# A change to a kernel

A Trainium2 kernel in raw Bass. Each change is traced through the code before it is run; then its result is given, and at the end why.

## The inputs

From the reference program:

~~~python
kernel_name = 'mk_seq_preln_d1_jaxref_r4_f75eec'
_drawn_inputs = setup_inputs
def setup_inputs(seed: int=0):
    np.random.seed(seed)
    _w = jnp.asarray
    def _L0_attn_setup():
        import jax, jax.numpy as jnp
        import numpy as np
        D_IN = 256
        D_OUT = 256
        key = jax.random.key(seed)
        kx, kq, kk, kv = jax.random.split(key, 4)
        x = jax.random.normal(kx, (4, 512, D_IN), dtype=jnp.float32)
        s = 1.0 / np.sqrt(D_IN)
        Wq = jax.random.uniform(kq, (D_IN, D_OUT), jnp.float32, -s, s)
        Wk = jax.random.uniform(kk, (D_IN, D_OUT), jnp.float32, -s, s)
        Wv = jax.random.uniform(kv, (D_IN, D_OUT), jnp.float32, -s, s)
        return {'x': x, 'Wq': Wq, 'Wk': Wk, 'Wv': Wv}
    _L0_attn_in = _L0_attn_setup()
    def _L0_ffn_setup():
        import jax, jax.numpy as jnp
        import numpy as np
        B, S, H = (2, 512, 256)
        E_ROUTED = 8
        TOP_K = 2
        I = 512
        key = jax.random.key(seed)
        ks = jax.random.split(key, 9)
        s = 0.02
        return {'x': jax.random.normal(ks[0], (B, S, H), dtype=jnp.float32), 'shared_gate': jax.random.normal(ks[1], (I, H), dtype=jnp.float32) * s, 'shared_up': jax.random.normal(ks[2], (I, H), dtype=jnp.float32) * s, 'shared_down': jax.random.normal(ks[3], (H, I), dtype=jnp.float32) * s, 'gate_w': jax.random.normal(ks[4], (E_ROUTED, H, I), dtype=jnp.float32) * s, 'up_w': jax.random.normal(ks[5], (E_ROUTED, H, I), dtype=jnp.float32) * s, 'down_w': jax.random.normal(ks[6], (E_ROUTED, I, H), dtype=jnp.float32) * s, 'router_w': jax.random.normal(ks[7], (E_ROUTED, H), dtype=jnp.float32) * s, 'routing_bias': jnp.zeros((E_ROUTED,), dtype=jnp.float32)}
    _L0_ffn_in = _L0_ffn_setup()
    _d = {'L0_attn_x': _L0_attn_in['x'], 'L0_attn_Wq': _L0_attn_in['Wq'], 'L0_attn_Wk': _L0_attn_in['Wk'], 'L0_attn_Wv': _L0_attn_in['Wv'], 'L0_ffn_shared_gate': _L0_ffn_in['shared_gate'], 'L0_ffn_shared_up': _L0_ffn_in['shared_up'], 'L0_ffn_shared_down': _L0_ffn_in['shared_down'], 'L0_ffn_gate_w': _L0_ffn_in['gate_w'], 'L0_ffn_up_w': _L0_ffn_in['up_w'], 'L0_ffn_down_w': _L0_ffn_in['down_w'], 'L0_ffn_router_w': _L0_ffn_in['router_w'], 'L0_ffn_routing_bias': _L0_ffn_in['routing_bias']}
    _x0 = _d['L0_attn_x']
    _d['L0_attn_x'] = jax.random.normal(jax.random.fold_in(jax.random.key(seed), 1), (8, 512, 256), dtype=_x0.dtype)
    del _x0
    return _d
def setup_inputs(seed=0):
    import zlib
    import numpy as np
    out = dict(_drawn_inputs(seed))
    spreads = {'L0_ffn_routing_bias': (0.0, 0.8)}
    factors = {'L0_ffn_gate_w': 3.398,
     'L0_ffn_up_w': 3.355,
     'L0_ffn_down_w': 3.355,
     'L0_ffn_router_w': 3.923,
     'L0_ffn_shared_gate': 2.858,
     'L0_ffn_shared_up': 2.692,
     'L0_ffn_shared_down': 2.703}
    for name, (base, spread) in spreads.items():
        noise = np.random.default_rng([zlib.crc32(name.encode()), seed]).standard_normal(out[name].shape)
        drawn = base * np.exp(spread * noise) if base else spread * noise
        out[name] = jnp.asarray(drawn.astype(out[name].dtype))
    for name, factor in factors.items():
        out[name] = (out[name] * factor).astype(out[name].dtype)
    return out
~~~

## The kernel

This version passes the check below. Parts that the changes do not touch are left out, as marked.

~~~python
from contextlib import ExitStack
import concourse.bass as bass
from concourse import mybir
F32 = mybir.dt.float32
F16 = mybir.dt.float16
U8 = mybir.dt.uint8
BF16 = mybir.dt.bfloat16
I32 = mybir.dt.int32
ALU = mybir.AluOpType
ACT = mybir.ActivationFunctionType
X = mybir.AxisListType.X
ds = bass.ds
P = 128
B, S, D = 8, 512, 256
T = B * S
E, TOPK, I = 8, 2, 512
NB = S // P
KD = D // P
KI = I // P
NP = NB * (NB + 1) // 2
TT = 256
HP = P // 2
UNITS = (TOPK * T - E) // HP + E
PAIRS = (TOPK * T // HP - 3 * E) // 4
HALVES = E - 1
QUADS = (TOPK * T // HP - 7 * E) // 8
MORE = PAIRS - 2 * QUADS
EARLY = 2 * (QUADS - 1)
SINGLES = (UNITS - 4 * PAIRS - HALVES) // 2
TAB = PAIRS + SINGLES + HALVES
EPS = 1e-5
WS = 16.0
NEG = -1e30
FAR = float(1 << 20)
MAT = KD * I
# ... lines 36 to 41 stand in the diff
RW = 2 * D + 2 * (1 + E)
RC = RW // 2
SHARED = T // TT
GROUPS = PAIRS // 2
FILL = 3
FIRST_ADDS = (("pair", 0), ("single", 0), ("single", 1), ("pair", 1), ("single", 2), ("single", 3), ("single", 4),
              ("pair", 2))
FIRST_SINGLES, FIRST_HALF = 6, 2
assert UNITS == 4 * PAIRS + 2 * SINGLES + HALVES and PAIRS % 2 == 0
def group_adds(i):
    return (("pair", 2 * i - 1), ("half", i - FIRST_HALF - 1), ("single", i + 3), ("pair", 2 * i))
def added():
    total, after = 0, {}
    for kind, n in [*FIRST_ADDS, *(a for i in range(2, GROUPS) for a in group_adds(i)), ("pair", PAIRS - 1)]:
        if 0 <= n < dict(pair=PAIRS, single=SINGLES, half=HALVES)[kind]:
            total += 32 if kind == "pair" else 16
            after[kind, n] = total
# ... lines 59 to 70 left out
def wait(eng, sem, value):
    if isinstance(value, int) and value <= 0:
        return
    eng.wait_ge(sem, value)
# ... lines 75 to 80 left out
    def __init__(self, eng, sem, per, run, k=0):
        self.eng, self.sem, self.per, self.run, self.k = eng, sem, per, run, k
# ... lines 83 to 89 left out
def build(nc, x, wq_t, wk_t, wv, w_all, router, bias, out):
    with ExitStack() as ctx:
        ctx.enter_context(nc.allow_low_precision(reason="sums of whole numbers below 2^24, written as int32"))
        def sb(name, width, dt):
            return ctx.enter_context(nc.sbuf_tensor(name, [P, width], dt))
        def sem(name):
            return ctx.enter_context(nc.semaphore(name))
        rows = nc.dram_tensor("rows", [ROWS, RC], I32, kind="Internal").ap()
        w = sb("w", (E + 1) * 2 * WJ, F16)
        x1 = sb("x1", B * NB * D, F32)
        wm = sb("wm", 2 * KD * D, F16)
        wvs = sb("wvs", 2 * KD * D, F16)
        rw = sb("rw", 2 * KD * E, F16)
        biases = sb("biases", NB * E, F32)
        nmr2 = sb("nmr2", NB, F32)
        xn32 = sb("xn32", NB * D, F32)
        xnrow = sb("xnrow", 2 * NB * D, F16)
        tt = sb("tt", 2 * KD * S, F16)
        v = sb("v", 2 * NB * D, F16)
        xnt = sb("xnt", 2 * KD * S, F16)
        p32 = sb("p32", 2 * S, F32)
        phl = sb("phl", 4 * S, F16)
        ptr = sb("ptr", 2 * NP * P, F16)
        xrow = [sb(f"xrow{k}", NB * RW, F16) for k in range(2)]
        xn2t = sb("xn2t", 2 * KD * S, F16)
# ... lines 115 to 120 stand in the diff
        ones = sb("ones", P, F16)
        halves = sb("halves", NB, F32)
        eidx = sb("eidx", E, F32)
        base = sb("base", NB * E, F32)
        tokidx = sb("tokidx", B * NB, I32)
        stats = sb("stats", NB * 6, F32)
        mv = [sb(f"mv{k}", NB * 2, F32) for k in range(2)]
        ve = [sb(f"ve{k}", NB, F32) for k in range(2)]
        rstd = [sb(f"rstd{k}", NB, F32) for k in range(2)]
        nmr = sb("nmr", NB, F32)
        mx = sb("mx", NB, F32)
        nm = sb("nm", NB, F32)
        sums = sb("sums", NB, F32)
        s16 = sb("s16", NB, F32)
        rs = sb("rs", NB, F32)
        z = sb("z", NB * E, F32)
        ez = sb("ez", NB * E, F32)
        pr = sb("pr", NB * E, F32)
        pr2 = sb("pr2", NB * E, F32)
        mx8 = sb("mx8", NB * E, F32)
        ix8 = sb("ix8", NB * E, mybir.dt.uint32)
        idxf = sb("idxf", TOPK * NB, F32)
        one_hot = sb("one_hot", TOPK * NB * E, F32)
        wv_ = sb("wv_", NB * E, F32)
        den = sb("den", NB, F32)
        rden = sb("rden", NB, F32)
        mask = sb("mask", NB * E, F16)
        msum = sb("msum", E, F32)
        cum = sb("cum", E, F32)
        cumh = sb("cumh", E, F16)
        pos = sb("pos", NB * E, F32)
        pm = sb("pm", TOPK * NB * E, F32)
        sidx = sb("sidx", TOPK * NB, I32)
        start_tab = sb("start_tab", TAB + 2, I32)
        w_tab = sb("w_tab", TAB + 2, I32)
        tneg = sb("tneg", TAB, F32)
# ... lines 157 to 163 stand in the diff
        xt = xn2t
        xs_t = ptr
        th_s = xn32
        h_s = xnrow
        ht = v
        ysb = (p32, phl[:, :].bitcast(F32))
        aux = wm[:, 0:16 * (1 + E)].bitcast(I32)
        aux_s = wm[:, 16 * (1 + E):24 * (1 + E)].bitcast(I32)
        ysb_s = tt[:, :].bitcast(F32)
        tabs = phl[:, :].bitcast(F32)
        tio, oh, ot = (tabs[:, i * PAIRS * E:(i + 1) * PAIRS * E] for i in range(3))
        tf = tabs[:, 3 * PAIRS * E:3 * PAIRS * E + 16 * E]
        ti = tabs[:, 3 * PAIRS * E + 16 * E:3 * PAIRS * E + 21 * E].bitcast(I32)
        tsum = tabs[:, 3 * PAIRS * E + 21 * E:3 * PAIRS * E + 21 * E + 2 * PAIRS]
        xh = x1[:, 0:4 * P].bitcast(F16)
        aux_h = x1[:, 4 * P:4 * P + 2 * (1 + E)].bitcast(I32)
        yh = x1[:, 8 * P:8 * P + 2 * D]
        th_h = th_s[:, 512:768]
        h_h = h_s[:, 1024:1536]
        bank = [ctx.enter_context(nc.psum_tensor(f"bank{i}", [P, 512], F32)) for i in range(8)]
        G, U, Y = [bank[0], bank[2]], [bank[1], bank[3]], bank[4]
        PT0, PT1, PT2 = bank[5], bank[6], bank[7]
        GS, US, YS = bank[6], bank[7], bank[5]
        T_BANK, V_BANK, S_BANK, PV_BANK = (PT0, PT1), (U[0], U[1]), (G[1], PT0, PT1, PT2), (G[0], PT2)
        c_rdy = sem("c_rdy")
        c_dve = sem("c_dve")
        c_pad = sem("c_pad")
        small_in = sem("small_in")
        x_in = [sem(f"x_in{b}") for b in range(B)]
        qk_in = sem("qk_in")
        wv_in = sem("wv_in")
# ... lines 195 to 201 stand in the diff
        ln1, ln2 = sem("ln1"), sem("ln2")
        shift1, shift2 = sem("shift1"), sem("shift2")
        rstd1_rdy, rstd2_rdy = sem("rstd1_rdy"), sem("rstd2_rdy")
        xn_put = sem("xn_put")
        xn2_put = sem("xn2_put")
        xn0_dve, xn0_mm, xn0_hi, xn0_lo = sem("xn0_dve"), sem("xn0_mm"), sem("xn0_hi"), sem("xn0_lo")
        xn_hi, xn2_hi = sem("xn_hi"), sem("xn2_hi")
        xn_lo = sem("xn_lo")
        xn2_lo = sem("xn2_lo")
        idx_put = sem("idx_put")
        id_part, id_rdy = sem("id_part"), sem("id_rdy")
        x7_mm, x7_hi, x7_lo = sem("x7_mm"), sem("x7_hi"), sem("x7_lo")
        xnt_in = sem("xnt_in")
        xn2t_in = [sem("xn2t_in0"), sem("xn2t_in1")]
        t_mm, t_hi, t_lo = sem("t_mm"), sem("t_hi"), sem("t_lo")
        v_mm, v_hi, v_lo = sem("v_mm"), sem("v_hi"), sem("v_lo")
        s_mm = sem("s_mm")
# ... lines 219 to 251 left out
        sp_past, pool_past, dve_past, act_past = (sem(f"{n}_past") for n in ("sp", "pool", "dve", "act"))
# ... lines 253 to 270 left out
        def xn2t_of(b):
            return xnt if b == B - 1 else (xn2t, xn2t_odd)[b % 2]
        def xnt_of(b):
            return xn2t_odd if b == 1 else xnt
        XN_BANK = (PT1, PT2)
        xnt4 = xnt[:, :].rearrange("p (n c r) -> p n c r", n=NB, r=P)
        def bank3(o):
            return o[:, :].rearrange("p (n r) -> p n r", r=P)
        def h_of_tile(t):
            return h_odd if isinstance(t, int) and t < SHARED and t % 2 else h
        def prefix_bank(r):
            return (Y, NB * E) if r == 0 else (PT1, 0) if r == B - 1 else (G[1], 0)
        def sidx_of(r):
            return stats[:, 0:TOPK * NB].bitcast(I32) if r == B - 1 else sidx[:, :]
        last_ident = xnrow[:, 0:2 * P].bitcast(F32)
        def y_part(ring, a):
            c = (ring % 2 * 2 + a) * D
# ... lines 288 to 293 stand in the diff
            at_ = part * WJ + off
            if isinstance(j, int):
                return w[:, j * (2 * WJ) + at_:j * (2 * WJ) + at_ + n]
            return w[:, :].bitcast(U8)[:, ds(j * (4 * WJ) + 2 * at_, 2 * n)].bitcast(F16)
        PASSES = ((0, 0), (0, 1), (1, 0))
        block = ctx.enter_context(nc.Block())
        @block.sync
        def _(sp):
            def x_load(b):
# ... lines 303 to 314 stand in the diff
                if b != 1:
                    wait(sp, s_mm, NB * (1 if b == 2 else b))
                sp.wait_ge(xn_lo, b)
                sp.dma_start_transpose(xnt_of(b)[:, :].rearrange("p (n r) -> p n r", r=P),
                                       xnrow[:, :]).then_inc(xnt_in, 16)
            def xn2_transpose(b, h2):
                if b < 0:
                    return
                dst = xn2t_of(b)
                if h2 == 0:
                    wait(sp, gu_mm, 4 * b - 4)
                sp.wait_ge(xn2_lo, 2 * b + h2 + 1)
                for n in (2 * h2, 2 * h2 + 1):
                    sp.dma_start_transpose(
                        dst[:, n * 4 * P:(n + 1) * 4 * P].rearrange("p (c r) -> p c r", r=P),
                        xrow[b % 2][:, n * RW:n * RW + 2 * D]).then_inc(xn2t_in[b % 2], 16)
            def p_transpose(b, q):
                wait(sp, pv_mm, 2 * b)
# ... lines 333 to 337 left out
            def out_base(b):
                if b < 0:
                    return
                sp.wait_ge(y_read, 2 * b + 2)
                sp.dma_start(out[ds(b * S, S), :].rearrange("(n p) d -> p n d", p=P),
                             blk(x1[:, ds(b * (NB * D), NB * D)])).then_inc(out_done, 16)
            x_load(0)
            sp.dma_start(v[:, 0:1024].bitcast(F32).rearrange("p (k d) -> p k d", k=KD),
                         wq_t.rearrange("(k p) d -> p k d", p=P)).then_inc(qk_in, 16)
            sp.dma_start(v[:, 1024:2048].bitcast(F32).rearrange("p (k d) -> p k d", k=KD),
                         wk_t.rearrange("(k p) d -> p k d", p=P)).then_inc(qk_in, 16)
            sp.dma_start(tt[:, 0:1024].bitcast(F32).rearrange("p (k d) -> p k d", k=KD),
                         wv.rearrange("(k p) d -> p k d", p=P)).then_inc(wv_in, 16)
            sp.dma_start(tt[:, 1024:1024 + 2 * KD * E].bitcast(F32).rearrange("p (k d) -> p k d", k=KD),
                         router.rearrange("(k p) d -> p k d", p=P)).then_inc(small_in, 16)
            sp.dma_start(biases[:, :], bias.partition_broadcast(P)).then_inc(small_in, 16)
            x_load(1)
            w_load(0)
            x_load(2)
            x_load(3)
# ... lines 358 to 428 stand in the diff
            w_load(34)
            w_load(35)
            def free_rows(read):
                gate(sp, gu_mm, read, sp_past)
            def free_aux(used):
                gate(sp, y_out, used, sp_past)
            def pair_row(n):
                return sp.value_load(start_tab[0:1, ds(place(n), 1)], min_val=0, max_val=ROWS - TT)
            def single_row(k):
                return sp.value_load(start_tab[0:1, ds(k + PAIRS, 1)], min_val=0, max_val=ROWS - P)
            def load_pair_rows(row, ring, read):
                slot = ring % 2
                free_rows(read)
                sp.dma_start_transpose(
                    xt[:, slot * 4 * TT:(slot + 1) * 4 * TT].rearrange("p (c r) -> p c r", r=TT),
                    rows[ds(row, TT), 0:D].bitcast(F16)).then_inc(xt_in[slot], 16)
            def load_pair_aux(row, ring, seen, used):
# ... lines 446 to 450 left out
            def load_single_rows(row, slot, read):
                gate(sp, gs_mm, read, sp_past)
                sp.dma_start_transpose(
                    xs_t[:, slot * 4 * P:(slot + 1) * 4 * P].rearrange("p (c r) -> p c r", r=P),
                    rows[ds(row, P), 0:D].bitcast(F16)).then_inc(xs_in[slot], 16)
            def load_single_aux(row, slot, seen, used):
                gate(sp, as_in[slot], seen, sp_past)
                free_aux(used)
                sp.dma_start(aux_s[:, slot * (1 + E):(slot + 1) * (1 + E)],
                             rows[ds(row, P), D:RC]).then_inc(as_in[slot], 16)
# ... lines 461 to 476 left out
            def hs_transpose(k, slot):
                gate(sp, ds_mm, k - 1, sp_past)
                gate(sp, fs_lo, k + 1, sp_past)
                sp.dma_start_transpose(
                    ht[:, slot * 8 * P:(slot + 1) * 8 * P].rearrange("p (c r) -> p c r", r=P),
# ... lines 482 to 536 left out
            out_base(5)
            out_base(6)
            out_base(7)
# ... lines 540 to 546 left out
        def _(pool):
            cc = nc.gpsimd
# ... lines 549 to 554 left out
            const(cc.iota(tokidx[:, :], pattern=[[P, B * NB]], base=0, channel_multiplier=1))
            pool.wait_ge(c_dve, 1)
            cc.iota(xrow[0][:, 0:RW].bitcast(I32)[:, D:D + 1], pattern=[[0, 1]], base=T,
                    channel_multiplier=1).then_inc(c_pad, 1)
            const(cc.memset(ident[:, :], 0.0))
            const(cc.memset(maskb[:, :], 0.0))
            const(cc.memset(ident32, 0.0))
            const(cc.memset(tri[:, :], 1.0))
            const(cc.memset(ones[:, :], 1.0))
            const(cc.memset(halves[:, :], -0.5))
            const_wait()
            const(cc.affine_select(out=ident[:, :], in_=ident[:, :], compare_op=ALU.not_equal, fill=1.0,
                                   base=0, pattern=[[-1, P]], channel_multiplier=1))
            const(cc.affine_select(out=ident32, in_=ident32, compare_op=ALU.not_equal, fill=1.0,
                                   base=0, pattern=[[-1, P]], channel_multiplier=1))
            const(cc.affine_select(out=maskb[:, :], in_=maskb[:, :], compare_op=ALU.is_ge, fill=NEG,
                                   base=0, pattern=[[-1, P]], channel_multiplier=1))
            const(cc.affine_select(out=tri[:, :], in_=tri[:, :], compare_op=ALU.is_gt, fill=0.0,
                                   base=0, pattern=[[1, P]], channel_multiplier=-1))
            imp = dict(allow_small_or_imprecise_dtypes=True)
            const(cc.iota(eidx[:, :], pattern=[[1, E]], base=0, channel_multiplier=0, **imp))
            const(cc.iota(base[:, :].rearrange("p (n e) -> p n e", n=NB), pattern=[[0, NB], [REG, E]],
                          base=P, channel_multiplier=0, **imp))
            const(cc.iota(tneg[:, 0:2 * QUADS], pattern=[[-TT, 2 * QUADS]], base=0, channel_multiplier=0, **imp))
            const(cc.iota(tneg[:, 2 * QUADS:PAIRS], pattern=[[-TT, MORE]], base=0, channel_multiplier=0, **imp))
            const(cc.iota(tneg[:, PAIRS:PAIRS + SINGLES], pattern=[[-P, SINGLES]], base=0, channel_multiplier=0, **imp))
            const(cc.iota(tneg[:, PAIRS + SINGLES:TAB], pattern=[[-HP, HALVES]], base=0, channel_multiplier=0, **imp))
            const_wait()
            def rstd_of(i, lns, run, rdy, put, per):
# ... lines 584 to 586 left out
                wait(pool, put, run * per)
                if put is xn_put and run == 1:
                    pool.wait_ge(xn0_dve, 1)
                cc.tensor_tensor(rstd[i][:, :], ve[i][:, :], halves[:, :], ALU.pow).then_inc(rdy, 1)
            def rstd1(b):
                rstd_of(0, ln1, b, rstd1_rdy, xn_put, 1)
            def rstd2(b):
                rstd_of(1, ln2, b, rstd2_rdy, xn2_put, 2)
            def xn_low(b):
                if b >= B:
                    return
                pool.wait_ge(xn_hi, b)
                cc.tensor_tensor(xnrow[:, :].rearrange("p (n c) -> p n c", n=NB)[:, :, D:2 * D], blk(xn32[:, :]),
                                 xnrow[:, :].rearrange("p (n c) -> p n c", n=NB)[:, :, 0:D],
                                 ALU.subtract).then_inc(xn_lo, 1)
            def xn2_low(b, h2):
                if b < 0:
                    return
                pool.wait_ge(xn2_hi, 2 * b + h2 + 1)
                r0 = xrow[b % 2][:, :].rearrange("p (n c) -> p n c", n=NB)[:, 2 * h2:2 * h2 + 2]
                cc.tensor_tensor(r0[:, :, D:2 * D], blk(xn32b)[:, 2 * h2:2 * h2 + 2], r0[:, :, 0:D],
                                 ALU.subtract).then_inc(xn2_lo, 1)
# ... lines 609 to 615 stand in the diff
                    return
                if b < 2:
                    pool.wait_ge(rows_zero, 16)
                else:
                    pool.wait_ge(rows_in[b % 2], scattered(b - 2))
                cc.tensor_copy(xrow[b % 2][:, :].bitcast(I32).rearrange("p (n c) -> p n c", n=NB)[:, :, D],
                               tokidx[:, b * NB:(b + 1) * NB]).then_inc(idx_put, 1)
            def scatter(b, first, last):
                if b < 0:
                    return
                if first == 0:
                    pool.wait_ge(sidx_rdy, b + 1)
                    pool.wait_ge(xn2_lo, 2 * b + 2)
                    pool.wait_ge(idx_put, b + 1)
                for m in range(first, last):
                    n = m % NB
                    cc.indirect_dma_start(
                        rows, bass.IndirectOffsetOnAxis(ap=sidx_of(b)[:, m:m + 1], axis=0),
                        xrow[b % 2][:, n * RW:(n + 1) * RW].bitcast(I32), None).then_inc(rows_in[b % 2], 16)
            def zero_rows():
                pool.wait_ge(c_dve, 1)
                pool.wait_ge(c_pad, 1)
                cc.dma_start(rows.rearrange("(e r) c -> r e c", e=E + 1)[0:P],
                             xrow[0][:, 0:RW].bitcast(I32).unsqueeze(1).to_broadcast([P, E + 1, RC])
                             ).then_inc(rows_zero, 16)
            def last_identity():
                pool.wait_ge(xnt_in, 16 * (B - 1))
                cc.memset(last_ident, 0.0).then_inc(id_part, 1)
                pool.wait_ge(id_part, 1)
                cc.affine_select(out=last_ident, in_=last_ident, compare_op=ALU.not_equal, fill=1.0,
                                 base=0, pattern=[[-1, P]], channel_multiplier=1).then_inc(id_rdy, 1)
            def table_iota():
                for q in range(NB):
                    pool.wait_ge(pt_in[q], 16 * B)
                cc.iota(tio.rearrange("p (t e) -> p t e", t=PAIRS), pattern=[[1, PAIRS], [0, E]],
                        base=0, channel_multiplier=0, **imp).then_inc(tio_rdy, 1)
            rstd1(0)
            rstd1(1)
            zero_rows()
            rstd1(2)
            xn_low(1)
            w_low(0)
            put_idx(0)
            w_low(1)
            xn_low(2)
            rstd1(3)
# ... lines 662 to 701 stand in the diff
            put_idx(6)
            xn2_low(6, 0)
            scatter(5, 0, 1)
            xn2_low(6, 1)
            w_low(28)
            scatter(5, 1, 4)
            w_low(29)
            scatter(5, 4, 5)
            w_low(30)
            scatter(5, 5, 8)
            last_identity()
            rstd2(7)
            table_iota()
            put_idx(7)
            w_low(31)
            scatter(6, 0, 4)
            pool.wait_ge(lg_mm, B)
# ... lines 719 to 721 left out
            w_low(32)
            w_low(33)
            scatter(7, 4, 8)
            w_low(34)
            w_low(35)
            def add_rows(index, part):
                cc.indirect_dma_start(out, bass.IndirectOffsetOnAxis(ap=index, axis=0), part, None,
# ... lines 729 to 737 left out
            def y_add_single(k):
                slot, cnt = (k, 16) if k < 4 else (k % 2, 16 * (k // 2))
                gate(pool, ys_read, k + 1, pool_past)
                gate(pool, as_in[slot], cnt, pool_past)
                gate(pool, y_out, before("single", k), pool_past)
                col = slot * (1 + E)
                add_rows(aux_s[:, col:col + 1], ysb_s[:, slot * D:(slot + 1) * D])
# ... lines 745 to 768 left out
                y_add_single(1)
                y_add(1)
                y_add_single(2)
                y_add_single(3)
                y_add_single(4)
                y_add(2)
            pool.wait_ge(out_done, 16 * B)
            pool.wait_ge(dump_in, 16)
            first_groups()
            for i in range(2, GROUPS - 1):
                group(i)
            y_add(PAIRS - 3)
            add_parts(PAIRS - 2)
            add_parts(PAIRS - 1)
        @block.scalar
        def _(act):
            a = nc.scalar
# ... lines 786 to 793 stand in the diff
                act.wait_ge(w_scaled, g + 1)
                if g == E * CHUNKS:
                    act.wait_ge(gu_mm, 4 * (B - 3) + 4)
# ... lines 797 to 803 stand in the diff
                act.wait_ge(shift1, b + 1)
                if b == 1:
                    act.wait_ge(xn0_mm, 2)
                wait(act, xn_lo, b - 1)
                for i in range(2 if b == 0 else NB):
                    ins = a.activation(xn32[:, i * D:(i + 1) * D], x1[:, ds(b * (NB * D) + i * D, D)],
                                       ACT.Identity, scale=rstd[0][:, i:i + 1], bias=nmr[:, i:i + 1])
                ins.then_inc(xn_put, 1)
            def xn_high(b):
                if b >= B:
                    return
                act.wait_ge(xn_put, b + 1)
                wait(act, xnt_in, 16 * b - 16)
                copy(xnrow[:, :].rearrange("p (n c) -> p n c", n=NB)[:, :, 0:D], blk(xn32[:, :])).then_inc(xn_hi, 1)
            def tanh(t, half):
                if isinstance(t, int) and t < 0:
                    return
                act.wait_ge(gu_mm, t * 2 + half + 1)
                wait(act, f_lo, t * 2 - 2 + half + 1)
                a.activation(th[:, half * 512:(half + 1) * 512], G[half][:, :], ACT.Tanh,
                             scale=0.5 / WS).then_inc(f_tanh, 1)
            def split_h(t, half):
# ... lines 826 to 831 left out
                wait(act, dn_mm, t * 2 - (4 if shared else 2) + half + 1)
                copy((h_of_tile(t) if shared else h)[:, half * 512:(half + 1) * 512],
# ... lines 834 to 837 left out
            def t_high(b, m):
# ... lines 839 to 843 left out
                wait(act, s_mm, b * NB)
                copy(tt[:, m * S:(m + 1) * S], T_BANK[m][:, :]).then_inc(t_hi, 1)
            def v_high(b, m):
# ... lines 847 to 849 left out
                wait(act, pv_mm, 2 * b)
                copy(v[:, m * S:(m + 1) * S], V_BANK[m][:, :]).then_inc(v_hi, 1)
            def exp_of(b, q):
                n = (q + 1) * P
                act.wait_ge(s_nm, NB * b + q + 1)
                if q == 0:
                    wait(act, sum_dve, 2 * b)
# ... lines 857 to 859 left out
            def p_high(b, q):
                act.wait_ge(s_exp, NB * b + q + 1)
                wait(act, pt_in[q], 16 * b)
                copy(p_part(q, 0), S_BANK[q][:, 0:(q + 1) * P]).then_inc(p_hi, 1)
# ... lines 864 to 872 left out
            def xn2_normalise(b, h2):
# ... lines 874 to 876 left out
                else:
                    wait(act, xn2_lo, 2 * b)
# ... lines 879 to 882 left out
            def xn2_high(b, h2):
# ... lines 884 to 892 left out
                copy(xrow[b % 2][:, :].rearrange("p (n c) -> p n c", n=NB)[:, 2 * h2:2 * h2 + 2, 0:D],
                     blk(xn2_of(b))[:, 2 * h2:2 * h2 + 2]).then_inc(xn2_hi, 1)
            def last_xn2_t_high(k):
                act.wait_ge(x7_mm, 2)
                act.wait_ge(s_mm, NB * B)
                copy(xnt4[:, :, k, :], bank3(XN_BANK[k])).then_inc(x7_hi, 1)
            def first_xn_high(k):
                act.wait_ge(xn0_mm, 2)
                copy(xnt4[:, :, k, :], bank3(XN_BANK[k])).then_inc(xn0_hi, 1)
            def wv_high():
                act.wait_ge(wv_in, 16)
                copy(wvs[:, 0:KD * D], tt[:, 0:1024].bitcast(F32), WS).then_inc(wv_hi, 1)
            def router_high():
                act.wait_ge(small_in, 32)
                copy(rw[:, 0:KD * E], tt[:, 1024:1024 + 2 * KD * E].bitcast(F32), WS).then_inc(rw_hi, 1)
            def wm_high():
                act.wait_ge(prep_mm, 1)
                copy(wm[:, 0:KD * D], PT0[:, :], WS).then_inc(wm_hi, 1)
# ... lines 911 to 914 left out
            w_scale(0)
# ... lines 916 to 918 left out
            w_scale(1)
            xn_high(1)
            w_high(0)
            t_high(0, 0)
            w_high(1)
# ... lines 924 to 931 left out
            exp_of(0, 2)
            p_high(0, 2)
            exp_of(0, 3)
            xn_high(2)
            p_high(0, 3)
            t_high(1, 0)
            w_scale(2)
            t_high(1, 1)
            w_high(2)
            w_scale(3)
            w_high(3)
            exp_of(1, 0)
            p_high(1, 0)
            exp_of(1, 1)
            p_high(1, 1)
            exp_of(1, 2)
# ... lines 948 to 982 stand in the diff
            xn2_high(1, 1)
            exp_of(2, 2)
            split_h(0, 0)
            p_high(2, 2)
            split_h(0, 1)
            t_high(3, 0)
            tanh(1, 0)
# ... lines 990 to 1045 stand in the diff
            for i in range(FILL, B - 1):
                iteration(i)
            xn2_high(6, 0)
            xn2_normalise(6, 1)
            exp_of(7, 0)
            p_high(7, 0)
            xn2_high(6, 1)
            tanh(10, 0)
            exp_of(7, 1)
            p_high(7, 1)
            exp_of(7, 2)
            p_high(7, 2)
            exp_of(7, 3)
            tanh(10, 1)
            split_h(10, 0)
            p_high(7, 3)
            w_scale(29)
# ... lines 1063 to 1065 left out
            w_high(29)
            w_scale(30)
            tanh(11, 1)
            split_h(11, 0)
            w_high(30)
            split_h(11, 1)
            w_scale(31)
            tanh(12, 0)
            w_high(31)
# ... lines 1075 to 1083 left out
            w_scale(32)
            last_xn2_t_high(0)
            tanh(13, 1)
            w_scale(33)
            split_h(13, 0)
            logits_exp(7)
            w_high(32)
            w_high(33)
# ... lines 1092 to 1100 left out
            w_scale(34)
            w_high(34)
            w_scale(35)
            w_high(35)
# ... lines 1105 to 1120 left out
            def y_copy_single(k, slot, cnt, free):
                j = expert(PAIRS + k)
                gate(act, as_in[slot], cnt, act_past)
                gate(act, y_out, free, act_past)
                gate(act, ds_mm, k + 1, act_past)
                a.activation(ysb_s[:, slot * D:(slot + 1) * D], YS[:, 0:D], ACT.Copy,
                             scale=score(aux_s[:, :], j, slot * (1 + E))).then_inc(ys_read, 1)
            def single_h(k):
                act.wait_ge(gs_mm, k + 1)
                wait(act, fs_lo, k)
                a.activation(th_s[:, 0:512], GS[:, :], ACT.Tanh, scale=0.5 / WS).then_inc(fs_tanh, 1)
                act.wait_ge(fs_h, k + 1)
                wait(act, hs_in, 16 * k)
                copy(h_s[:, 0:512], th_s[:, 0:512]).then_inc(fs_hi, 1)
# ... lines 1135 to 1160 left out
            def y_copy_half(m):
                slot = m % 2
                j = expert(PAIRS + SINGLES + m)
                gate(act, ah_in[slot], 16 * (m // 2) + 16, act_past)
                gate(act, y_out, after("half", m - 2), act_past)
                gate(act, dh_mm, m + 1, act_past)
                a.activation(yh[0:HP, slot * D:(slot + 1) * D], YS[0:HP, 0:D], ACT.Copy,
                             scale=score(aux_h[0:HP, :], j, slot * (1 + E))).then_inc(yh_read, 1)
            def half_h(m):
                act.wait_ge(gh_mm, m + 1)
                wait(act, fh_lo, m)
                a.activation(th_h, GS[:, 0:TT], ACT.Tanh, scale=0.5 / WS).then_inc(fh_tanh, 1)
                act.wait_ge(fh_h, m + 1)
                wait(act, dh_mm, m)
                copy(h_h[:, 0:TT], th_h).then_inc(fh_hi, 1)
# ... lines 1176 to 1204 left out
            def last_group():
# ... lines 1206 to 1220 left out
                for c in range(2):
                    act.wait_ge(f_h, t * 2 + 2 + c)
                    copy(h[:, 512 + c * TT:512 + (c + 1) * TT], th[:, 512 + c * TT:512 + (c + 1) * TT]).then_inc(f_hi, 1)
# ... lines 1224 to 1231 left out
        def _(dve):
# ... lines 1233 to 1247 left out
            def aggregate(b, i, lns, shifted, tile):
                done = b * LN_STEPS
                dve.wait_ge(lns, done + 1)
                wait(dve, shifted, b)
# ... lines 1252 to 1259 left out
            def stats_1(b):
                if b < B:
                    dve.wait_ge(x_in[b], 16)
                    stats_of(b, ln1, stats1)
            def aggregate_1(b):
                if b < B:
                    aggregate(b, 0, ln1, shift1, stats1)
            def shift_1(b):
                if b < B:
                    dve.wait_ge(rstd1_rdy, b + 1)
                    wait(dve, xn_put, b)
# ... lines 1271 to 1278 left out
            def shift_2(b):
                dve.wait_ge(rstd2_rdy, b + 1)
                wait(dve, xn2_put, 2 * b)
# ... lines 1282 to 1414 left out
            def minus_max(b, q):
                dve.wait_ge(s_max, NB * b + q + 1)
                if q == 0:
                    wait(dve, s_exp, NB * b)
# ... lines 1419 to 1682 left out
            for i in range(FILL, B - 1):
# ... lines 1684 to 1837 left out
        def _(pe):
# ... lines 1839 to 1851 left out
            def gate_up(t, half, j, moving, shape3, covered=False, mats=(0, 1)):
                if not covered:
                    pe.wait_ge(f_h, t * 2 - 2 + half + 1)
                for m in mats:
                    o = (G[half], U[half])[m]
                    for i in range(2):
# ... lines 1858 to 1861 left out
                        for k in range(KD):
                            for ws, ms in PASSES:
                                ins = mm(dst, w_ap(j, ws, m * MAT + k * I + (2 * half + i) * P, P),
# ... lines 1865 to 1868 left out
            def first_transposes(h):
# ... lines 1870 to 1874 left out
                ins.then_inc(xn0_mm, 1)
            def down_half(t, half, j, o):
# ... lines 1877 to 1879 left out
                for i in (2 * half, 2 * half + 1):
                    for hs, ws in PASSES:
                        for a in range(2):
                            ins = mm(o[:, a * D:(a + 1) * D],
                                     hb[:, (hs * KI + i) * TT + a * P:(hs * KI + i) * TT + (a + 1) * P],
                                     w_ap(j, ws, 2 * MAT + i * D, D), start=(cnt == 0),
# ... lines 1886 to 1908 left out
            def logits(r):
                o = PT0 if r == B - 1 else Y
                xn2_ready(r)
                if r < B - 1:
                    wait(pe, y_read, 2 * r - 2)
# ... lines 1914 to 1939 left out
            def pv(b, first, last):
                if first == 0:
                    pe.wait_ge(v_lo, 2 * b + 2)
                    wait(pe, f_sg, 4 * (b - 2) + 3)
# ... lines 1944 to 1961 left out
            def t_product(b, first, last):
                if b >= B:
                    return
                wait(pe, xnt_in, b * 16)
# ... lines 1966 to 1979 left out
            def v_product(b, first, last):
                if b >= B:
                    return
                wait(pe, xnt_in, b * 16)
# ... lines 1984 to 1986 left out
                for m in range(first, last):
                    wait(pe, f_h, 4 * (b - 3) + 3 + m)
# ... lines 1989 to 1999 left out
            def scores(b, first, last):
                for q in range(first, last):
# ... lines 2002 to 2008 left out
                    elif q == 3:
                        wait(pe, x1_put, NB * b)
# ... lines 2011 to 2020 left out
            def shared_gate_up(t, half):
                c, i = divmod(t, 2)
                if t == 0 and half == 0:
                    pe.wait_ge(w_lo, CHUNKS)
# ... lines 2025 to 2034 left out
                wait(pe, f_h, t * 2 - 2 + half + 1)
                gate_up(t, half, 0, half_batch(xn24(c), i), True, covered=True)
            def shared_down(t, first, last):
                c, i = divmod(t, 2)
                if first == 0:
# ... lines 2040 to 2043 left out
                    wait(pe, y_read, t)
# ... lines 2045 to 2107 left out
            for i in range(FILL, B - 1):
# ... lines 2109 to 2144 left out
            def single_gate_up(k, slot, cnt, halves_done=None):
                j = expert(k + PAIRS)
                pe.wait_ge(xs_in[slot], cnt)
                wait(pe, fs_h, k)
                if halves_done is not None:
                    pe.wait_ge(fh_h, halves_done)
                for m, o in enumerate((GS, US)):
                    cnt = 0
                    for kk in range(KD):
                        for xs, ws in PASSES:
                            c = slot * 4 + xs * KD + kk
                            ins = mm(o[:, :], xs_t[:, c * P:(c + 1) * P], w_ap(j, ws, m * MAT + kk * I, I),
# ... lines 2157 to 2159 left out
            def single_down(k, slot, halves_read=None):
                j = expert(k + PAIRS)
                pe.wait_ge(hs_in, 16 * k + 16)
                wait(pe, ys_read, k)
# ... lines 2164 to 2166 left out
                for i in range(KI):
                    for hs, ws in PASSES:
                        c = slot * 8 + hs * KI + i
                        ins = mm(YS[:, 0:D], ht[:, c * P:(c + 1) * P], w_ap(j, ws, 2 * MAT + i * D, D),
# ... lines 2171 to 2173 left out
            def pair_moving(slot):
                return lambda c: xt[:, (slot * 4 + c) * TT:(slot * 4 + c + 1) * TT]
# ... lines 2176 to 2213 left out
            def half_gate_up(m, slot, cnt, singles, chunks):
                j = expert(m + (PAIRS + SINGLES))
                if 0 in chunks:
                    pe.wait_ge(xh_in[slot], cnt)
                    pe.wait_ge(fs_h, singles)
                    wait(pe, fh_h, m)
                for i in chunks:
                    for mat, o in enumerate((GS, US)):
                        cnt = 0
                        for k in range(KD):
                            for ws, ms in PASSES:
                                c = (slot * 4 + ms * KD + k) * P
                                ins = mm(o[:, i * HP:(i + 1) * HP], w_ap(j, ws, mat * MAT + k * I + i * P, P),
# ... lines 2227 to 2230 left out
            def half_down(m, singles):
# ... lines 2232 to 2234 left out
                wait(pe, yh_read, m)
                cnt = 0
                for i in range(KI):
                    for hs, ws in PASSES:
                        ins = mm(YS[0:HP, 0:D], h_h[:, (hs * KI + i) * HP:(hs * KI + i + 1) * HP],
                                 w_ap(j, ws, 2 * MAT + i * D, D), start=(cnt == 0), stop=(cnt == 3 * KI - 1))
# ... lines 2241 to 2273 left out
            def down_parts(t, j, pieces):
                pe.wait_ge(y_read, t)
                for low, chunks, parts in pieces:
                    pe.wait_ge(f_lo, t * 2 + low)
                    for a in parts:
                        for i in chunks:
                            for k, (hs, ws) in enumerate(PASSES):
                                ins = mm(PARTS[a][:, 0:D],
                                         h[:, (hs * KI + i) * TT + a * P:(hs * KI + i) * TT + (a + 1) * P],
                                         w_ap(j, ws, 2 * MAT + i * D, D), start=(i == 0 and k == 0),
# ... lines 2284 to 2286 left out
            def last_gate_up(t, j, moving):
# ... lines 2288 to 2290 left out
                for i, banks in enumerate(LAST_CHUNKS):
                    for m, o in enumerate(banks):
                        cnt = 0
                        for k in range(KD):
                            for ws, ms in PASSES:
                                ins = mm(o[:, 0:TT], w_ap(j, ws, m * MAT + k * I + (2 + i) * P, P),
# ... lines 2297 to 2316 left out
            pe.wait_ge(w_lo, (E + 1) * CHUNKS)
# ... lines 2318 to 2322 left out
def kernel(**inputs):
# ... lines 2324 to 2335 left out
    arrays = {
# ... lines 2337 to 2340 left out
        "w_all": np.ascontiguousarray(np.concatenate(cols, axis=1)),
# ... lines 2342 to 2349 left out
~~~

## The check

Each version is built for the chip and then run in the instruction-level simulator with its race detector on. The run must end, and the outputs must be finite and agree with the reference within bounds. A version can fail by a data race, a semaphore race, a deadlock, NaN or inf, wrong values, a read of memory that it has not written, or a refusal by the build. The simulator fills memory that was never written with NaN and refuses most reads of bytes that still belong to an earlier tile.

## Change 1, to the kernel above

~~~diff
--- before.py
+++ after.py
@@ -36,6 +36,7 @@
 WJ = 3 * MAT
 CH = WJ // 4
 CHUNKS = 4
+STAGES = 3
 REG = T + P
 SPARE = E * REG
 ROWS = (E + 1) * REG
@@ -115,6 +116,7 @@
         th = sb("th", 2 * 2 * TT, F32)
         h = sb("h", 2 * KI * TT, F16)
         wst = sb("wst", 2 * CH, F32)
+        stats1 = sb("stats1", NB * 6, F32)
         ident = sb("ident", P, BF16)
         maskb = sb("maskb", P, BF16)
         tri = sb("tri", P, F16)
@@ -157,7 +159,7 @@
         spare = w[:, E * 2 * WJ:(E + 1) * 2 * WJ]
         xn2t_odd = spare[:, 0:2 * KD * S]
         xn32b = spare[:, 2048:4096].bitcast(F32)
-        stats1 = spare[:, 4096:4096 + 2 * NB * 6].bitcast(F32)
+        wst_spare = spare[:, 4096:4096 + 2 * CH].bitcast(F32)
         phl1 = spare[:, 5632:6144]
         ident32 = spare[:, 4144:4144 + 2 * P].bitcast(F32)
         h_odd = p32[:, :].bitcast(F16)
@@ -195,7 +197,7 @@
         prep_mm = sem("prep_mm")
         wv_hi, rw_hi, wm_hi = sem("wv_hi"), sem("rw_hi"), sem("wm_hi")
         wv_lo, rw_lo, wm_lo = sem("wv_lo"), sem("rw_lo"), sem("wm_lo")
-        w_in = [sem("w_in0"), sem("w_in1")]
+        w_in = [sem(f"w_in{i}") for i in range(STAGES)]
         w_scaled, w_hi = sem("w_scaled"), sem("w_hi")
         w_lo = sem("w_lo")
         dump_in = sem("dump_in")
@@ -288,6 +290,11 @@
             return ysb[ring // 2][:, c:c + D]
         PARTS = (Y, GS)
         LAST_CHUNKS = ((G[1], U[1]), (US, YS))
+        def stage_of(g):
+            return 0 if g == (E + 1) * CHUNKS - 1 else g % STAGES
+        def staged(g):
+            slot = stage_of(g)
+            return wst_spare if slot == 2 else wst[:, slot * CH:(slot + 1) * CH]
         def blk(t3):
             return t3.rearrange("p (n d) -> p n d", n=NB)
         def w_ap(j, part, off, n):
@@ -303,12 +310,15 @@
                 if b < B:
                     sp.dma_start(blk(x1[:, b * NB * D:(b + 1) * NB * D]),
                                  x[b * S:(b + 1) * S, :].rearrange("(n p) d -> p n d", p=P)).then_inc(x_in[b], 16)
+            def first_chunk(i):
+                return 5 * i - 6
             def w_load(g):
                 if g >= (E + 1) * CHUNKS:
                     return
-                wait(sp, w_lo, g - 1)
-                sp.dma_start(wst[:, (g % 2) * CH:(g % 2 + 1) * CH],
-                             w_all[:, g * CH:(g + 1) * CH]).then_inc(w_in[g % 2], 16)
+                wait(sp, w_lo, g - 1 if stage_of(g) != g % STAGES else g - STAGES + 1)
+                if g == 2:
+                    sp.wait_ge(xn0_mm, 2)
+                sp.dma_start(staged(g), w_all[:, g * CH:(g + 1) * CH]).then_inc(w_in[stage_of(g)], 16)
             def xn_transpose(b):
                 if b >= B:
                     return
@@ -358,71 +368,64 @@
             w_load(1)
             sp.wait_ge(c_dve, 2)
             sp.dma_start(out[T:T + P, :], p32[:, 0:D]).then_inc(dump_in, 16)
+            w_load(2)
             xn_transpose(1)
-            w_load(2)
+            w_load(3)
             p_transpose(0, 0)
             p_transpose(0, 1)
-            w_load(3)
             p_transpose(0, 2)
             p_transpose(0, 3)
             xn_transpose(2)
+            w_load(4)
             x_load(4)
-            w_load(4)
             p_transpose(1, 0)
             p_transpose(1, 1)
-            w_load(5)
             p_transpose(1, 2)
             p_transpose(1, 3)
-            w_load(6)
             xn2_transpose(0, 0)
             xn2_transpose(0, 1)
+            w_load(5)
+            xn_transpose(3)
             x_load(5)
-            w_load(7)
-            xn_transpose(3)
             p_transpose(2, 0)
-            w_load(8)
+            w_load(6)
             xn2_transpose(1, 0)
             p_transpose(2, 1)
             xn2_transpose(1, 1)
-            w_load(9)
             p_transpose(2, 2)
             p_transpose(2, 3)
+            w_load(7)
+            w_load(8)
+            w_load(9)
             w_load(10)
-            w_load(11)
-            w_load(12)
             def iteration(i):
-                if i > FILL:
-                    out_base(i - 3)
-                    w_load(4 * i + 1)
+                g = first_chunk(i)
                 xn2_transpose(i - 1, 0)
                 if i > FILL:
-                    w_load(4 * i + 2)
+                    w_load(g + 2)
                 xn2_transpose(i - 1, 1)
-                if i == FILL:
-                    w_load(4 * i + 1)
                 p_transpose(i, 0)
                 xn_transpose(i + 1)
                 if i == FILL:
-                    w_load(4 * i + 2)
+                    w_load(g + 2)
                 p_transpose(i, 1)
                 p_transpose(i, 2)
                 p_transpose(i, 3)
-                if i == FILL:
-                    out_base(i - 3)
-                w_load(4 * i + 3)
-                w_load(4 * i + 4)
+                w_load(g + 3)
+                w_load(g + 4)
+                out_base(i - 3)
                 x_load(i + 3)
+                w_load(g + 5)
+                w_load(g + 6)
             for i in range(FILL, B - 1):
                 iteration(i)
-            w_load(29)
             xn2_transpose(6, 0)
+            w_load(31)
             xn2_transpose(6, 1)
             p_transpose(7, 0)
-            w_load(30)
             p_transpose(7, 1)
             p_transpose(7, 2)
             p_transpose(7, 3)
-            w_load(31)
             w_load(32)
             w_load(33)
             out_base(4)
@@ -609,7 +612,9 @@
             def w_low(g):
                 j, c = divmod(g, CHUNKS)
                 pool.wait_ge(w_hi, g + 1)
-                cc.tensor_tensor(w_ap(j, 1, c * CH, CH), wst[:, (g % 2) * CH:(g % 2 + 1) * CH],
+                if g == E * CHUNKS + 1:
+                    pool.wait_ge(w_lo, g)
+                cc.tensor_tensor(w_ap(j, 1, c * CH, CH), staged(g),
                                  w_ap(j, 0, c * CH, CH), ALU.subtract).then_inc(w_lo, 1)
             def put_idx(b):
                 if b < 0:
@@ -662,40 +667,38 @@
             w_low(2)
             w_low(3)
             rstd2(0)
-            w_low(4)
-            w_low(5)
             xn2_low(0, 0)
             xn2_low(0, 1)
-            w_low(6)
             xn_low(3)
+            w_low(4)
             rstd2(1)
             rstd1(4)
-            w_low(7)
             xn2_low(1, 0)
             put_idx(1)
-            w_low(8)
             xn2_low(1, 1)
             scatter(0, 0, 3)
-            w_low(9)
+            w_low(5)
             scatter(0, 3, 5)
-            w_low(10)
             scatter(0, 5, 8)
-            w_low(11)
+            w_low(6)
             rstd2(2)
+            w_low(7)
             def iteration(i):
+                g = 5 * i - 6
                 xn2_low(i - 1, 0)
-                w_low(4 * i)
+                w_low(g - 1)
                 xn2_low(i - 1, 1)
                 xn_low(i + 1)
                 scatter(i - 2, 0, 2)
                 rstd1(i + 2)
                 scatter(i - 2, 2, 3)
                 put_idx(i - 1)
-                w_low(4 * i + 1)
+                w_low(g)
                 scatter(i - 2, 3, 5)
-                w_low(4 * i + 2)
+                w_low(g + 1)
                 scatter(i - 2, 5, 8)
-                w_low(4 * i + 3)
+                w_low(g + 2)
+                w_low(g + 3)
                 rstd2(i)
             for i in range(FILL, B - 1):
                 iteration(i)
@@ -786,8 +789,8 @@
             def copy(o, i, scale=1.0):
                 return a.activation(o, i, ACT.Copy, scale=scale)
             def w_scale(g):
-                piece = wst[:, (g % 2) * CH:(g % 2 + 1) * CH]
-                act.wait_ge(w_in[g % 2], 16 * (g // 2 + 1))
+                piece = staged(g)
+                act.wait_ge(w_in[stage_of(g)], 16 * ((g + 1) // STAGES + 1 if stage_of(g) != g % STAGES else g // STAGES + 1))
                 copy(piece, piece, WS).then_inc(w_scaled, 1)
             def w_high(g):
                 j, c = divmod(g, CHUNKS)
@@ -797,7 +800,7 @@
                     act.wait_ge(xn2_lo, 2 * B - 2)
                     act.wait_ge(pt_in[1], 16 * B)
                     act.wait_ge(ln1, B * LN_STEPS)
-                copy(w_ap(j, 0, c * CH, CH), wst[:, (g % 2) * CH:(g % 2 + 1) * CH]).then_inc(w_hi, 1)
+                copy(w_ap(j, 0, c * CH, CH), staged(g)).then_inc(w_hi, 1)
             def xn_normalise(b):
                 if b >= B:
                     return
@@ -948,35 +951,27 @@
             p_high(1, 2)
             v_high(1, 0)
             v_high(1, 1)
-            w_scale(4)
-            w_high(4)
             t_high(2, 0)
-            w_scale(5)
             exp_of(1, 3)
             p_high(1, 3)
-            w_high(5)
             xn2_normalise(0, 0)
             xn2_high(0, 0)
             xn2_normalise(0, 1)
             t_high(2, 1)
             xn2_high(0, 1)
-            w_scale(6)
-            w_high(6)
             xn_normalise(3)
             xn_high(3)
+            w_scale(4)
+            w_high(4)
             v_high(2, 0)
             exp_of(2, 0)
             v_high(2, 1)
             p_high(2, 0)
             exp_of(2, 1)
-            w_scale(7)
             p_high(2, 1)
-            w_high(7)
             logits_exp(0)
             xn2_normalise(1, 0)
             xn2_high(1, 0)
-            w_scale(8)
-            w_high(8)
             tanh(0, 0)
             xn2_normalise(1, 1)
             tanh(0, 1)
@@ -990,56 +985,59 @@
             exp_of(2, 3)
             p_high(2, 3)
             tanh(1, 1)
-            w_scale(9)
-            w_high(9)
-            w_scale(10)
             logits_exp(1)
-            w_high(10)
+            w_scale(5)
+            w_high(5)
             split_h(1, 0)
             split_h(1, 1)
             xn_normalise(4)
             xn_high(4)
-            w_scale(11)
-            w_high(11)
+            w_scale(6)
+            w_high(6)
             v_high(3, 0)
             t_high(3, 1)
             v_high(3, 1)
-            w_scale(12)
-            w_high(12)
+            w_scale(7)
+            w_high(7)
+            w_scale(8)
+            w_high(8)
             xn2_normalise(2, 0)
             def iteration(i):
+                g = 5 * i - 6
                 xn2_high(i - 1, 0)
                 xn2_normalise(i - 1, 1)
                 exp_of(i, 0)
                 p_high(i, 0)
                 xn2_high(i - 1, 1)
+                w_scale(g)
                 tanh(2 * i - 4, 0)
                 exp_of(i, 1)
                 p_high(i, 1)
                 exp_of(i, 2)
                 p_high(i, 2)
                 split_h(2 * i - 4, 0)
+                w_high(g)
                 tanh(2 * i - 4, 1)
                 exp_of(i, 3)
                 p_high(i, 3)
-                w_scale(4 * i + 1)
+                w_scale(g + 1)
                 tanh(2 * i - 3, 0)
                 split_h(2 * i - 4, 1)
                 logits_exp(i - 1)
-                w_high(4 * i + 1)
-                w_scale(4 * i + 2)
+                w_high(g + 1)
+                w_scale(g + 2)
                 tanh(2 * i - 3, 1)
-                w_high(4 * i + 2)
+                w_high(g + 2)
                 xn_normalise(i + 2)
                 split_h(2 * i - 3, 0)
                 t_high(i + 1, 0)
                 split_h(2 * i - 3, 1)
                 t_high(i + 1, 1)
-                w_scale(4 * i + 3)
-                w_high(4 * i + 3)
+                w_scale(g + 3)
+                w_high(g + 3)
                 xn_high(i + 2)
-                w_scale(4 * i + 4)
-                w_high(4 * i + 4)
+                w_scale(g + 4)
+                w_high(g + 4)
                 v_high(i + 1, 0)
                 xn2_normalise(i, 0)
                 v_high(i + 1, 1)
~~~

### Trace

1. The hunks, in order.
- `STAGES = 3`.
- `stats1` becomes its own SBUF tensor.
- `wst_spare` takes spare[4096:5632] f16, where `stats1` was; it lies across `ident32`.
- `w_in` grows to three semaphores.
- `stage_of` and `staged` are added.
- `w_load` gets new gates.
- SP loads are reordered and iteration uses `5*i-6`.
- `w_low` gets a wait at chunk 33.
- Pool, `w_scale`, `w_high` and ACT orders are changed to match.

2. Space. Bytes per partition: `w` 110592, `x1` 32768, `wm` and `wvs` 4096, `rw`, `biases` and `nmr2` 208. Seven 4096 tensors (`xn32` to `phl`) add 28672, `ptr` 5120, `xrow` 8480. `xn2t`, `th` and `h` add 12288, `wst` 6144, `stats1` 96, the four 256-byte constants 1024. The small tensors, with TAB=45, add 2956. The total is 212444. The SBUF page of the Trainium skill gives about 208 KiB usable, 212992. Rounding each tensor up to 32 bytes would add 292, giving 212736. It fits, narrowly.

3. Bounds. MAT=1024, WJ=3072, CH=768. `wst_spare` is spare[4096:4096+1536] = 4096:5632, or 768 F32. `xn2t_odd` ends at 2048, `xn32b` ends at 4096, `phl1` starts at 5632. The only named overlap is `ident32` at 4144:4400. The F32 start is 4-byte aligned, and the operand is SBUF for the DMA, ACT and Pool, so it is legal for each.

4. Is `ident32` still read when chunk 2 lands on it? `if g == 2: sp.wait_ge(xn0_mm, 2)` precedes the DMA. `first_transposes` increments `xn0_mm` once per call, and ACT itself waits for 2, so both transposes have finished. TensorE matmuls complete in program order. The last batch uses `last_ident` in `xnrow`. No printed later reader of `ident32` exists; the PE body is left out.

5. Could that wait hang SP? The transposes depend on x block 0 and the constants, and every load issued for that start (`x_load(0)` to `x_load(3)`, weights, `small_in`) is ahead of `w_load(2)`. `xn_normalise(1)` needs the same `xn0_mm` before SP's `xn_transpose(1)` could proceed. Nothing new is required.

6. Slot reuse. For ordinary g the wait is `w_lo >= g-2`, so chunk g-3 is subtracted: g=3 waits 1, g=17 waits 15, g=34 waits 32. `w_low(g-3)` follows `w_hi`, so both readers of the slot are done. Chunk 35 goes to slot 0 instead of slot 2; its predecessor there is 33, and it waits `w_lo >= 34`, which covers chunk 33.

7. Counts on `w_in`. Slot 0 takes 0,3,...,33 (12 loads), then 35. For 35 the wait is 16*((36)//3+1)=16*13, the thirteenth load. g=33 waits 16*12. Slot 1 takes 1,...,34, with g=34 waiting 16*12. Slot 2 takes 2,...,32, with g=32 waiting 16*11. Each slot has one load in flight, so no partial increments mix.

8. Expert 8's own chunks. Low halves start at 3072: chunk 32 writes 3072:3840, 33 writes 3840:4608, 34 writes 4608:5376, 35 writes 5376:6144. Chunk 32 is staged at 4096:5632, so does `w_low(33)` destroy it while `w_low(32)`, or ACT, reads it? `pool.wait_ge(w_lo, g)` with g=33 means `w_low(32)` completed, and `w_hi >= 34` means `w_high(32)` did. Chunks 33, 34 and 35 are staged in `wst`. High halves reach 3072 only. The `phl1` and `xn32b` regions keep the gates in `w_high(32)` (`xn2_lo`, `pt_in[1]`).

9. Does each chunk appear once, in order? SP: 0 to 10; i=3 (g=9) loads 11,12,13,14,15; i=4 (g=14) 16 to 20; i=5 21 to 25; i=6 26 to 30; then 31 to 35. ACT: 0 to 8, then 9-13, 14-18, 19-23, 24-28, then 29 onward. Pool: 0 to 7, then 8-12, 13-17, 18-22, 23-27, then 28 onward. All are complete.

10. Deadlock before the loop.
- `w_load(3)` needs `w_low(0)`, behind `xn_low(1)`: no SP transpose is needed.
- `w_load(5)` needs `w_low(2)`; ACT's `w_high(2)` follows `t_high(1,1)`, whose `xn_transpose(1)` is issued.
- `w_load(7)` needs `w_high(4)`, after `xn_high(3)`, which needs `xn_transpose(2)`: issued.
- `w_load(8)` needs `w_low(5)`, behind `xn2_low(1,1)` and `scatter(0,0,3)`, and `w_high(5)`, after `logits_exp(1)`: both transposes of batch 1 are issued.
- `w_load(10)` needs `w_low(7)`, behind `rstd2(2)`, and `w_high(7)`, after `v_high(3,1)`. The inputs are `p_transpose(2,3)` and `xn_transpose(3)`, both earlier on SP.

ACT continues through chunk 8, as `w_load(8)` is ahead of `w_load(10)`. Batch 2's normalisation comes after those on ACT, so no SP transpose of iteration 3 can be a prerequisite.

11. Deadlock in the loop. At i=3, `w_load(11)` needs `w_low(8)`, and `w_high(8)` is before the loop. `w_load(12)` needs `w_high(9)`, after `split_h(2,0)`; `w_load(13)` needs `w_high(10)`, after `logits_exp(2)`, whose `xn2_transpose(2)` is issued. `out_base(0)` needs `y_read` 2, tiles 0 and 1. `w_load(14)` and `w_load(15)` need `w_high(11)` and `w_high(12)`; chunks 11 and 12 are loaded, and `t_high(4,1)` uses `xn_transpose(4)`, issued.

At i=4, `w_load(16)` needs `w_low(13)`, right after `xn2_low(3,0)`, and `w_high(13)` from the previous iteration. `out_base(1)` follows the p transposes, later than before, and `x_load(7)` follows it. At i=6 the loads 26 to 30 repeat the pattern.

12. The tail. `w_load(31)` stands before `xn2_transpose(6,1)` and needs `w_low(28)`, behind `xn2_low(6,1)` on Pool. That needs `xn2_high(6,1)`, after `p_high(7,0)`, which waits `pt_in[0]` of batch 6: issued. `xn2_transpose(6,1)` itself needs the same `xn2_lo`, so the new wait adds only `w_high(28)`, already past. `w_load(32)` needs `w_low(29)`; ACT's `w_high(29)` follows `p_high(7,3)`. `w_low(33)` waits on an earlier Pool instruction: no cycle.

13. `stats1` moves away from `spare`, so its tie to `w_high(32)` through `ln1` becomes surplus, not missing. Its uses go through `stats_of` and `aggregate`, whose bodies are partly left out; first writes come from `stats_1`.

14. Weighing. No fault is found. The riskiest new access is chunk 2's DMA onto `ident32`, closed by `sp.wait_ge(xn0_mm, 2)`; next is `w_low(33)` over chunk 32's staging, closed by its `w_lo` wait. The remaining doubts are the thin space margin and the left-out PE and DVE order. The forecast is that the version should pass.

Verdict before the run: it passes the check (chance of passing: 88 in 100).

### Result

The version passed the check.

## Why change 1 passed

A near version failed with a data race:

~~~text
RaceCondition: Single-core race (core 0)
WRITE(w) without proper synchronization with prior op WRITE(w) that updates w_in2 to 192, but this WRITE only waited on w_in2 >= 176. The prior op is SDMA packets on HWDGE queue of SP (qSPDynamicHW) engines 0,1,2,3,4,5,6,7,8,9,10,11,12,13,14,15 (#121 on engine 0).
Prior Instruction I-305 :  SP DMACopy wait:S[w_lo]>=33 out=[dt.float32@w_set+26624:[[27648, 128], [1, 768]]] in=[dt.float32@w_all_set+26880:[[27648, 128], [1, 768]]] queue=qSPDynamicHW mode=Copy oob_is_err=True cce_op=AluOpType.bypass single_packet=False ant_dge_precooked=True  update:S[w_in2]+=16
[cut]
~~~

From that version to this one:

~~~diff
--- before.py
+++ after.py
@@ -291,6 +291,8 @@
         PARTS = (Y, GS)
         LAST_CHUNKS = ((G[1], U[1]), (US, YS))
+        def stage_of(g):
+            return 0 if g == (E + 1) * CHUNKS - 1 else g % STAGES
         def staged(g):
-            slot = g % STAGES
+            slot = stage_of(g)
             return wst_spare if slot == 2 else wst[:, slot * CH:(slot + 1) * CH]
         def blk(t3):
@@ -314,8 +316,8 @@
                 if g >= (E + 1) * CHUNKS:
                     return
-                wait(sp, w_lo, g - STAGES + 1)
+                wait(sp, w_lo, g - 1 if stage_of(g) != g % STAGES else g - STAGES + 1)
                 if g == 2:
                     sp.wait_ge(xn0_mm, 2)
-                sp.dma_start(staged(g), w_all[:, g * CH:(g + 1) * CH]).then_inc(w_in[g % STAGES], 16)
+                sp.dma_start(staged(g), w_all[:, g * CH:(g + 1) * CH]).then_inc(w_in[stage_of(g)], 16)
             def xn_transpose(b):
                 if b >= B:
@@ -789,5 +791,5 @@
             def w_scale(g):
                 piece = staged(g)
-                act.wait_ge(w_in[g % STAGES], 16 * (g // STAGES + 1))
+                act.wait_ge(w_in[stage_of(g)], 16 * ((g + 1) // STAGES + 1 if stage_of(g) != g % STAGES else g // STAGES + 1))
                 copy(piece, piece, WS).then_inc(w_scaled, 1)
             def w_high(g):
~~~

The easiest place to break was the last weight chunk. Expert 8's low halves are written into `spare`: chunk 33 into 3840:4608, chunk 34 into 4608:5376, chunk 35 into 5376:6144. `wst_spare` is spare[4096:5632], so all three cross it.

With plain `g % STAGES`, chunk 35 falls in slot 2. Its load then waits only `w_lo` >= 33, so nothing orders it against `w_low(33)` or `w_low(34)`. Neither order would serve: after them the load overwrites finished low halves, and before them they overwrite the staged chunk that `w_low(35)` still has to read.

The near version's message shows this. The prior SP DMA waits `w_lo` >= 33 and writes at 26624, which is 24576 (start of `spare` in F32) plus 2048, hence `wst_spare`. It brings `w_in2` to 192, the twelfth load of slot 2, chunk 35. The other write knew only 176, chunk 32's load. That writer is cut off; likely it is `w_low(33)` or `w_low(34)`.

`return 0 if g == (E + 1) * CHUNKS - 1 else g % STAGES` moves chunk 35 to `wst`, and its load waits `w_lo` >= 34, so chunk 33 has left slot 0. ACT waits 16*13, the thirteenth load there. Chunk 32 still uses `wst_spare`; `pool.wait_ge(w_lo, g)` with g = 33 keeps `w_low(33)` off it until it is subtracted.

The rule, from the message: two writes to the same bytes, one of them an SP DMA's, need a wait that orders them.

On a chip. No chip run of this version is shown, and a pass in the simulator leaves that open.

The trace in hindsight. The forecast was right. Step 6 (chunk 35 in slot 0, `w_lo` >= 34), step 7 (thirteenth load) and step 8 (chunks 33 to 35 staged in `wst`) decided it. 

The byte sum 212444, the load counts and the chunk lists recount correctly. Step 14 ranked chunk 2's load over `ident32` as riskiest, with chunk 32's staging next; the near version shows that chunk 35's slot was the live one, which step 6 closed without naming the overlap it avoids.

Steps 4, 11 and 13 rest partly on left-out bodies. The pass settles the space margin, and the left-out order and the deadlock doubts for the simulator only.

To carry over. When a staging slot is laid in memory that the same loop later fills, compare the last chunks' destinations with the slot and check that no load uses the slot once those bytes receive final data. A wait for the slot's previous user does not show that, and a longer wait would only let the load overwrite the finished data; here the load had to move.
